# A change to a kernel

A Trainium2 kernel in raw Bass. Each change is traced through the code before it is run; then its result is given, and at the end why.

## The inputs

The reference program's inputs, by name, type and shape:

~~~text
x: float32 [32, 128, 512]
ctx_2048: float32 [32, 128, 512]
mask_Bx1xSxS2_ff0: float32 [32, 1, 128, 128]
L0_xattn_Wq: float32 [512, 512]
L0_xattn_bq: float32 [512]
L0_xattn_Wk: float32 [512, 128]
L0_xattn_bk: float32 [128]
L0_xattn_Wv: float32 [512, 128]
L0_xattn_bv: float32 [128]
L0_xattn_Wo: float32 [512, 512]
L0_xattn_bo: float32 [512]
L0_xattn_gamma: float32 [512]
L0_xattn_beta: float32 [512]
L1_xattn_ln1_w: float32 [512]
L1_xattn_ln1_b: float32 [512]
L1_xattn_ln2_w: float32 [512]
L1_xattn_ln2_b: float32 [512]
L1_xattn_maa_x: float32 [512]
L1_xattn_maa_w1: float32 [512, 160]
L1_xattn_maa_w2: float32 [5, 32, 512]
L1_xattn_maa_stack: float32 [5, 512]
L1_xattn_time_decay: float32 [512]
L1_xattn_decay_w1: float32 [512, 64]
L1_xattn_decay_w2: float32 [64, 512]
L1_xattn_faaaa: float32 [32, 16]
L1_xattn_Wr: float32 [512, 512]
L1_xattn_Wk: float32 [512, 512]
L1_xattn_Wv: float32 [512, 512]
L1_xattn_Wg: float32 [512, 512]
L1_xattn_Wo: float32 [512, 512]
L1_xattn_gn_w: float32 [512]
L1_xattn_gn_b: float32 [512]
L1_xattn_ffn_maa_k: float32 [512]
L1_xattn_ffn_maa_r: float32 [512]
L1_xattn_ffn_Wk: float32 [512, 512]
L1_xattn_ffn_Wr: float32 [512, 512]
L1_xattn_ffn_Wv: float32 [512, 512]
~~~

## The kernel

This version passes the check below. Parts that the changes do not touch are left out, as marked.

~~~python
from contextlib import ExitStack
import concourse.bass as bass
from concourse import mybir
P = 128
B, L, E = 32, 128, 512
NC = E // P
NB = 2
G = B // NB
T = NB * L
KVH, NH, HD = 8, 32, 16
GRP = NH // KVH
HC = P // HD
MAA, DEC = 32, 64
EPS0, EPS = 1e-6, 1e-5
# ... lines 15 to 20 stand in the diff
for _n, _w in (("bq", 4), ("bk", 1), ("ln1_w", 4), ("ln1_b", 4), ("ln2_w", 4), ("ln2_b", 4), ("maa_x", 4),
               ("maa", 20), ("td", 4), ("u", 4), ("gn_w", 4), ("gn_b", 4), ("mk", 4), ("mr", 4)):
    COLS[_n] = (sum(w for _, w in COLS.values()), _w)
NCOL = sum(w for _, w in COLS.values())
MIX = [1, 3, 0, 2, 4]
UNIT_D = [0, 4, 1, 5, 2, 6, 3, 7]
UNITS = NC * len(UNIT_D)
SLOTS = 6
SCORES = NB * 2 * NC
class Signal:
    def __init__(self, sem, per, by=1):
        self.sem, self.per, self.by = sem, per, by
    def after(self, g, n):
        return (g * self.per + n) * self.by
# ... lines 35 to 37 left out
        for key, bank in jobs:
# ... lines 39 to 41 left out
    def of(self, key):
        return self.place[key][0]
    def earlier(self, key, g):
        k, n = self.place[key]
        return g * self.uses[k] + n
    def through(self, key, g):
        return self.earlier(key, g) + 1
def due(value):
    return not isinstance(value, int) or value > 0
def ring(jobs, banks):
    return [(key, banks[n % len(banks)]) for n, key in enumerate(jobs)]
def attention_slots():
    slots = {}
# ... lines 55 to 63 stand in the diff
        if n % 4 == 3:
            k = n // 4
            at(s + 4, "values", k)
            if k % 2:
                at(s + 4, "gather", k // 2)
                at(s + 5, "project", k // 2)
                for name, after in (("norm0", 6), ("apply0", 7), ("affine0", 7), ("norm1", 9), ("apply1", 10)):
                    at(s + after, name, k // 2)
    s += 11
    at(s, "turn_n", 0), at(s, "turn_n", 1), at(s + 1, "shift", 0), at(s + 3, "low", 0)
# ... lines 74 to 80 stand in the diff
            ("B", "proj", 2), ("D", "turn_m", 0), ("D", "turn_m", 1), ("D", "shift2", 0), ("B", "mix", 4),
            ("B", "proj", 3), ("D", "ffn_k", 0), ("D", "ffn_k", 1), ("D", "ffn_r", 0), ("D", "ffn_r", 1),
            ("D", "ffn_v", 0), ("D", "ffn_v", 1), ("B", "keep", 0), ("B", "proj", 4)]
NO_PRODUCT = ("norm", "values", "gather", "norm0", "apply0", "affine0", "norm1", "apply1", "shift")
def x_jobs():
    a = [(s[0], s[1]) for slot in A_SLOTS for s in slot if s[0] not in NO_PRODUCT]
    b = []
    for sec, name, n in DB_STEPS:
        if sec == "B" and name == "mix":
            b += [("mix", 2 * n), ("mix", 2 * n + 1)]
        if sec == "B" and name == "proj":
            b += [("tdecay", 0)] if n == 0 else []
            b += [("proj", 2 * n), ("proj", 2 * n + 1)]
    return ring(a + b, [0, 1, 2, 4])
def y_jobs():
    c = [(("state_v", u), 5 + u % 2) for u in range(UNITS)] + [(("readout", h), 7) for h in range(NC)]
    d = [(name, n) for sec, name, n in DB_STEPS if sec == "D" and name not in ("groupnorm", "norm2", "apply2", "shift2")]
    return c + ring(d, [5, 6, 7])
def build(nc, x, ctx, mask, w, out):
    XB, YB = Banks(x_jobs()), Banks(y_jobs())
    ctxs = ExitStack()
    with ctxs:
        def sb(name, shape):
            return ctxs.enter_context(nc.sbuf_tensor(name, [P] + list(shape), F32))
        def sem(name):
            return ctxs.enter_context(nc.semaphore(name))
        wq, wk, wv, wo = sb("wq", [NC, E]), sb("wk", [NC, P]), sb("wv", [NC, P]), sb("wo", [NC, E])
        w1, w2s, dw1 = sb("w1", [NC, 5 * MAA]), sb("w2s", [E]), sb("dw1", [NC, DEC])
        low2 = sb("low2", [E])
        big = {n: sb(n, [NC, E]) for n in ("wr", "wkk", "wvv", "wg", "wo2", "fk", "fr", "fv")}
        rows = sb("rows", [3 * E + P])
        bo_r, gam_r, bet_r, bv_r = (rows[:, 0:E], rows[:, E:2 * E], rows[:, 2 * E:3 * E], rows[:, 3 * E:])
        cols = sb("cols", [NCOL])
# ... lines 114 to 120 stand in the diff
        bqn, bkm = sb("bqn", [NC]), sb("bkm", [2])
        def col(name, c):
            o = COLS[name][0] + c
            return cols[:, o:o + 1]
        xin, keep = sb("xin", [NB, E]), sb("keep", [NB, E])
        cin, nmask, s0 = sb("cin", [NB, E]), sb("nmask", [NB, L]), sb("s0", [NC, NB, HD])
        kbd, vpad = sb("kbd", [NB, KVH, L]), sb("vpad", [NB, KVH, 32])
        prev, prev2 = sb("prev", [NC, NB, 2]), sb("prev2", [NC, NB])
# ... lines 129 to 136 stand in the diff
        vs = sb("vs", [T])
        U = sb("shared", [8464])
        at = [0]
        def view(n, pattern=None, **k):
            ap = U[:, at[0]:at[0] + n]
            at[0] += n
            assert at[0] <= 8464
            return ap.rearrange(pattern, **k) if pattern else ap
        xT = view(NC * T, "p (c b t) -> p c b t", c=NC, b=NB)
        cT = view(NC * T, "p (c b t) -> p c b t", c=NC, b=NB)
        qT = view(NC * T, "p (c b t) -> p c b t", c=NC, b=NB)
        pr = view(4 * 4 * L, "p (s j t) -> p s j t", s=4, j=4)
        pT = view(4 * NC * L, "p (j c t) -> p j c t", j=4, c=NC)
        oT = view(NB * NC * L, "p (b c t) -> p b c t", b=NB, c=NC)
        at[0] = 0
        lnb = view(NB * E, "p (b e) -> p b e", b=NB)
        xnT = view(NC * NB * (L + 1), "p (c b t) -> p c b t", c=NC, b=NB)
# ... lines 154 to 156 left out
        mnT = view(NC * NB * (L + 1), "p (c b t) -> p c b t", c=NC, b=NB)
# ... lines 158 to 160 left out
        e1 = lnb.rearrange("p b e -> p (b e)").rearrange("p (c b t) -> p c b t", c=NC, b=NB)
        gth = e1
        kk = mnT.rearrange("p c b t -> p (c b t)")[:, 0:NC * T].rearrange("p (c b t) -> p c b t", c=NC, b=NB)
        stf = st.ap().rearrange("p s n -> p (s n)") if hasattr(st, "ap") else st[:].rearrange("p s n -> p (s n)")
        sq = stf[:, 0:NC * T].rearrange("p (c n) -> p c n", c=NC)
        ln2 = stf[:, 0:NB * E].rearrange("p (b e) -> p b e", b=NB)
        sx2 = stf[:, NC * T:2 * NC * T].rearrange("p (c b t) -> p c b t", c=NC, b=NB)
        bank = [ctxs.enter_context(nc.psum_tensor(f"bank{n}", [P, 512], F32)) for n in range(8)]
        filled = [sem(f"bank{n}_filled") for n in range(8)]
        emptied = [sem(f"bank{n}_emptied") for n in range(8)]
        loaded_w = [sem(f"loaded_w{n}") for n in range(4)]
# ... lines 172 to 188 left out
        rows2 = Signal(sem("prev_row_before_ln2"), 1)
        st_n = [Signal(sem(f"ln{n}_stats"), NB) for n in range(3)]
        ag_n = [Signal(sem(f"ln{n}_aggr"), NB) for n in range(3)]
        rs_n = [Signal(sem(f"ln{n}_var_eps"), NB) for n in range(3)]
        pw_n = [Signal(sem(f"ln{n}_rstd"), NB) for n in range(3)]
        ap_n = [Signal(sem(f"ln{n}_applied"), NB) for n in range(3)]
        gammad = Signal(sem("gamma_done"), NB)
        betad = Signal(sem("beta_done"), NB)
        shifted = Signal(sem("shifted"), 1)
# ... lines 198 to 203 stand in the diff
        first = Signal(sem("first_state"), UNITS)
        outer = Signal(sem("outer_done"), UNITS)
        scanned = Signal(sem("scan_done"), UNITS)
        weighed = Signal(sem("state_times_r"), UNITS)
        summed = Signal(sem("state_summed"), UNITS // 2)
        rk_done = Signal(sem("r_times_k"), NC)
        diag = Signal(sem("diag_done"), NC)
        squared = Signal(sem("squared"), 2)
        newton = Signal(sem("newton"), 11)
# ... lines 213 to 231 left out
        block = ctxs.enter_context(nc.Block())
        @block.sync
        def _(sp):
# ... lines 235 to 248 left out
            def load_s(g):
                if due(first.after(g, 0)):
                    sp.wait_ge(first.sem, first.after(g, 0))
                src = sg[g][:, 2 * E:2 * E + HD * E].rearrange("b (c p d) -> p c b d", c=NC, p=P)
# ... lines 253 to 258 left out
            def wload(n, dst, src):
                sp.dma_start(dst, src).then_inc(loaded_w[n], 16)
            load_c(0)
            wload(0, consts[:], w["consts"])
            wload(0, cols[:], w["columns"])
            wload(0, rows[:], w["rows"].to_broadcast([P, 3 * E + P]))
            sp.dma_start(xin[:], xg[0]).then_inc(loaded_x.sem, 16)
            for dst, n in ((wk, "wk"), (wv, "wv"), (wq, "wq"), (wo, "wo")):
                wload(1, dst[:], w[n].rearrange("(c p) n -> p c n", p=P))
            sp.dma_start(nmask[:], mg[0]).then_inc(loaded_m.sem, 16)
            wload(2, w1[:], w["w1"].rearrange("(c p) n -> p c n", p=P))
            wload(2, w2s[:], w["w2"][0:P, :])
            wload(2, low2[2 * MAA:3 * MAA, :], w["w2"][P:P + MAA, :])
            wload(2, low2[0:DEC, :], w["dw2"])
            wload(2, dw1[:], w["dw1"].rearrange("(c p) n -> p c n", p=P))
# ... lines 274 to 280 stand in the diff
            load_c(1)
            load_m(1)
            load_x(1)
            def turn(i):
                load_c(i + 2)
                load_m(i + 2)
                load_s(i + 1)
                store(i)
                load_x(i + 2)
            turn(0)
# ... lines 291 to 297 left out
        W_COUNT = [3 * 16, 4 * 16, 9 * 16, 6 * 16]
# ... lines 299 to 309 left out
        def _(pe):
            mm, tr = nc.tensor.matmul, nc.tensor.transpose
            def turn_x(g, b):
                if b == 0:
                    pe.wait_ge(loaded_x.sem, loaded_x.after(g, 1))
                bi = XB.of(("turn_x", b))
                ps = bank[bi]
                if due(XB.earlier(("turn_x", b), g)):
                    pe.wait_ge(emptied[bi], XB.earlier(("turn_x", b), g))
# ... lines 319 to 331 left out
            def key(g, _):
# ... lines 333 to 337 left out
                for c in range(NC):
                    last = mm(ps[:, 0:T], wk[:, c, :], cT[:, c], start=c == 0, stop=c == NC - 1)
                last.then_inc(filled[bi], 1)
            def value(g, _):
# ... lines 342 to 345 left out
                for b in range(NB):
                    for c in range(NC):
                        last = mm(ps[:, b * P:(b + 1) * P], cT[:, c, b, :], wv[:, c, :],
                                  start=c == 0, stop=c == NC - 1)
                last.then_inc(filled[bi], 1)
            def query(g, p):
                if p == 0:
                    pe.wait_ge(emptied[XB.of(("turn_x", 1))], XB.through(("turn_x", 1), g))
                bi = XB.of(("query", p))
                ps = bank[bi]
                if due(XB.earlier(("query", p), g)):
                    pe.wait_ge(emptied[bi], XB.earlier(("query", p), g))
                for q in range(2):
                    c = 2 * p + q
                    for e in range(NC):
                        last = mm(ps[:, q * T:(q + 1) * T], wq[:, e, c * P:(c + 1) * P], xT[:, e],
                                  start=e == 0, stop=e == NC - 1)
                last.then_inc(filled[bi], 1)
            def score(g, n):
# ... lines 365 to 367 left out
                if n in (0, 2):
                    pe.wait_ge(emptied[XB.of(("query", n // 2))], XB.through(("query", n // 2), g))
# ... lines 370 to 373 left out
                mm(ps[:], qT[:, c, b, :], kbd[:, b, 4 * half:4 * half + 4, :],
# ... lines 375 to 384 left out
            def values(g, k):
# ... lines 386 to 392 left out
                for j in (0, 2, 1, 3):
                    h = 4 * half + j
                    r = 32 * (h // 2)
                    last = mm(bank[3][r:r + 32, :], vpad[:, b, h, :], pT[:, j], start=h % 2 == 0, stop=h % 2 == 1)
                last.then_inc(valued.sem, 1)
            def project(g, b):
# ... lines 399 to 403 left out
                for c in range(NC):
                    last = mm(ps[:], oT[:, b, c, :], wo[:, c, :], start=c == 0, stop=c == NC - 1)
                last.then_inc(filled[bi], 1)
            A = dict(turn_x=turn_x, turn_c=turn_c, key=key, value=value, query=query, score=score,
                     turn_p=turn_p, values=values, project=project)
            def spread(g, u):
                h, d = u // 8, UNIT_D[u % 8]
                if u == 0:
                    pe.wait_ge(emptied[XB.of(("proj", 7))], XB.through(("proj", 7), g))
                bi = YB.of(("state_v", u))
                ps = bank[bi]
# ... lines 415 to 421 stand in the diff
                bi = YB.of(("readout", h))
                ps = bank[bi]
                if due(YB.earlier(("readout", h), g)):
                    pe.wait_ge(emptied[bi], YB.earlier(("readout", h), g))
                mm(ps[:, T:2 * T], ublk[:, h, :], rk[:, h % 2, :], start=True, stop=True).then_inc(filled[bi], 1)
            def reduce(g, q):
                m, h = q % 4, q // 4
                if m == 0:
                    bonus(g, h)
                pe.wait_ge(weighed.sem, weighed.after(g, 2 * q + 2))
                ps = bank[7]
                for u in (2 * q, 2 * q + 1):
                    for s in range(2):
                        d = UNIT_D[u % 8] + 8 * s
                        o = 24 - 8 * (d % 4)
                        last = mm(ps[32 * (d // 4):32 * (d // 4) + 32, 0:T], ebase[:, o:o + 32],
                                  st[:, u % SLOTS, s * T:(s + 1) * T], start=m == 0, stop=m == 3)
                last.then_inc(summed.sem, 1)
            def ca(gc, ga):
                if gc is None:
                    pe.wait_ge(loaded_w[0], W_COUNT[0])
                for s in range(CA_SLOTS):
                    if gc is not None and s < UNITS:
                        spread(gc, s)
                    if gc is not None and s >= 4 and s % 2 == 0 and (s - 4) // 2 < UNITS // 2:
                        reduce(gc, (s - 4) // 2)
                    if ga is not None and s < len(A_SLOTS):
                        for name, n in A_SLOTS[s]:
                            if gc is None and name == "key":
                                pe.wait_ge(loaded_w[1], W_COUNT[1])
                            if gc is None and name == "low":
                                pe.wait_ge(loaded_w[2], W_COUNT[2])
# ... lines 454 to 471 left out
            def low(g, _):
# ... lines 473 to 477 left out
                for c in range(NC):
                    mm(ps[:, 0:T], w1[:, c, 0:P], x5[:, 0, c], start=c == 0, stop=c == NC - 1)
                for c in range(NC):
                    last = mm(ps[64:96, T:2 * T], w1[:, c, P:P + MAA], x5[:, 0, c], start=c == 0, stop=c == NC - 1)
                last.then_inc(filled[bi], 1)
            def mix(g, k):
# ... lines 484 to 486 left out
                for p in range(2):
                    bi = XB.of(("mix", 2 * k + p))
                    ps = bank[bi]
                    if due(XB.earlier(("mix", 2 * k + p), g)):
                        pe.wait_ge(emptied[bi], XB.earlier(("mix", 2 * k + p), g))
                    for q in range(2):
                        c = 2 * p + q
                        if f < 4:
                            last = mm(ps[:, q * T:(q + 1) * T], w2s[:, c * P:(c + 1) * P], th[:, f, :],
                                      start=True, stop=True)
                        else:
                            last = mm(ps[:, q * T:(q + 1) * T], low2[64:96, c * P:(c + 1) * P], th5[64:96, :],
                                      start=True, stop=True)
                    last.then_inc(filled[bi], 1)
            def proj(g, k):
                pe.wait_ge(mixed.sem, mixed.after(g, 2 * k + 2))
                if k == 0:
# ... lines 504 to 507 left out
                    for c in range(NC):
                        last = mm(ps[0:DEC, 0:T], dw1[:, c, :], x5[:, 0, c], start=c == 0, stop=c == NC - 1)
                    last.then_inc(filled[bi], 1)
                    pe.wait_ge(emptied[XB.of(("tdecay", 0))], XB.through(("tdecay", 0), g))
                    for p in range(2):
                        bi = XB.of(("proj", p))
                        ps = bank[bi]
                        if due(XB.earlier(("proj", p), g)):
                            pe.wait_ge(emptied[bi], XB.earlier(("proj", p), g))
                        for q in range(2):
                            c = 2 * p + q
                            last = mm(ps[:, q * T:(q + 1) * T], low2[0:DEC, c * P:(c + 1) * P], dt[0:DEC, :],
# ... lines 520 to 523 left out
                for p in range(2):
                    bi = XB.of(("proj", 2 * k + p))
                    ps = bank[bi]
                    if due(XB.earlier(("proj", 2 * k + p), g)):
                        pe.wait_ge(emptied[bi], XB.earlier(("proj", 2 * k + p), g))
                    for q in range(2):
                        c = 2 * p + q
                        for e in range(NC):
                            last = mm(ps[:, q * T:(q + 1) * T], wt[:, e, c * P:(c + 1) * P], x5[:, k % 2, e],
                                      start=e == 0, stop=e == NC - 1)
                    last.then_inc(filled[bi], 1)
            def mean(g, p):
                pe.wait_ge(emptied[YB.of(("readout", 2 * p + 1))], YB.through(("readout", 2 * p + 1), g))
                bi = YB.of(("mean", p))
                ps = bank[bi]
                if due(YB.earlier(("mean", p), g)):
                    pe.wait_ge(emptied[bi], YB.earlier(("mean", p), g))
                for q in range(2):
                    last = mm(ps[:, q * T:(q + 1) * T], meanb, att[:, 2 * p + q, :], start=True, stop=True)
                last.then_inc(filled[bi], 1)
            def var(g, _):
                pe.wait_ge(squared.sem, squared.after(g, 2))
                bi = YB.of(("var", 0))
                ps = bank[bi]
                if due(YB.earlier(("var", 0), g)):
                    pe.wait_ge(emptied[bi], YB.earlier(("var", 0), g))
                for c in range(NC):
                    last = mm(ps[32 * c:32 * c + 32, 0:T], meanb[:, 0:32], sq[:, c, :], start=True, stop=True)
                last.then_inc(filled[bi], 1)
            def spread_rstd(g, p):
# ... lines 554 to 558 left out
                for q in range(2):
                    last = mm(ps[:, q * T:(q + 1) * T], bsel[:, 2 * p + q, :], dg[:, 0, :], start=True, stop=True)
                last.then_inc(filled[bi], 1)
            def out_(g, b):
# ... lines 563 to 567 left out
                for c in range(NC):
                    last = mm(ps[:], att[:, c, b * P:(b + 1) * P], big["wo2"][:, c, :], start=c == 0, stop=c == NC - 1)
# ... lines 570 to 582 left out
            def ffn_k(g, p):
# ... lines 584 to 588 left out
                for q in range(2):
                    c = 2 * p + q
                    for e in range(NC):
                        last = mm(ps[:, q * T:(q + 1) * T], big["fk"][:, e, c * P:(c + 1) * P], xk[:, e],
                                  start=e == 0, stop=e == NC - 1)
                last.then_inc(filled[bi], 1)
            def ffn_r(g, b):
# ... lines 596 to 600 left out
                for c in range(NC):
                    last = mm(ps[:], xr[:, c, b, :], big["fr"][:, c, :], start=c == 0, stop=c == NC - 1)
                last.then_inc(filled[bi], 1)
            def ffn_v(g, b):
# ... lines 605 to 608 left out
                    pe.wait_ge(emptied[bi], YB.earlier(("ffn_v", b), g))
                for c in range(NC):
                    last = mm(ps[:], kk[:, c, b, :], big["fv"][:, c, :], start=c == 0, stop=c == NC - 1)
                last.then_inc(filled[bi], 1)
            BD = dict(turn_n=turn_n, low=low, mix=mix, proj=proj, mean=mean, var=var, spread=spread_rstd, out=out_, turn_m=turn_m,
                      ffn_k=ffn_k, ffn_r=ffn_r, ffn_v=ffn_v)
            def db(gd, gb):
                for sec, name, n in DB_STEPS:
                    g = gd if sec == "D" else gb
                    if g is not None and name in BD:
# ... lines 619 to 624 stand in the diff
            fn = nc.scalar.activation
            def evac_turn(name, dst):
                def step(g, b):
                    if b == 0 and name == "turn_c":
                        if due(XB.through(("proj", 9), g - 1)):
                            act.wait_ge(emptied[XB.of(("proj", 9))], XB.through(("proj", 9), g - 1))
                        if due(final.after(g - 1, 0)):
                            act.wait_ge(final.sem, final.after(g - 1, 0))
                    bi = XB.of((name, b))
                    ps = bank[bi]
                    act.wait_ge(filled[bi], XB.through((name, b), g))
                    fn(dst[:, :, b, :], ps[:].rearrange("p (c t) -> p c t", c=NC), ACT.Copy).then_inc(emptied[bi], 1)
                return step
            def key(g, _):
# ... lines 639 to 643 left out
                for h in range(KVH):
                    r = slice(32 * (h // 2), 32 * (h // 2) + 32)
                    last = fn(kbd[r, :, h, :], ps[r, 0:T].rearrange("p (b t) -> p b t", b=NB), ACT.Identity,
                              bias=bkm[r, h % 2:h % 2 + 1], scale=parity[r, h % 2:h % 2 + 1])
                last.then_inc(emptied[bi], 1)
            def query(g, p):
                bi = XB.of(("query", p))
                ps = bank[bi]
                act.wait_ge(filled[bi], XB.through(("query", p), g))
                for q in range(2):
                    c = 2 * p + q
                    last = fn(qT[:, c], ps[:, q * T:(q + 1) * T].rearrange("p (b t) -> p b t", b=NB), ACT.Identity,
                              bias=bqn[:, c:c + 1], scale=-0.25)
                last.then_inc(emptied[bi], 1)
            def score(g, n):
                act.wait_ge(emptied[XB.of(("score", n))], XB.through(("score", n), g))
                for j in range(4):
                    last = fn(pr[:, n % 4, j, :], pr[:, n % 4, j, :], ACT.Exp, bias=least[:, n, j:j + 1], scale=-1.0,
                              accum_out=rsum[:, n, j:j + 1])
                last.then_inc(exped.sem, 1)
            def turn_p(g, n):
# ... lines 665 to 670 left out
                fn(pT[:, :, n % 4, :], ps[:].rearrange("p (j t) -> p j t", j=4), ACT.Copy).then_inc(emptied[bi], 1)
            def gather(g, b):
                act.wait_ge(valued.sem, valued.after(g, 2 * b + 2))
                fn(oT[:, b], bank[3][:].rearrange("p (c t) -> p c t", c=NC), ACT.Copy).then_inc(gathered.sem, 1)
            A = dict(turn_x=evac_turn("turn_x", xT), turn_c=evac_turn("turn_c", cT), key=key, query=query,
                     score=score, turn_p=turn_p, gather=gather)
            def ca(gc, ga):
                if gc is None:
                    act.wait_ge(zeroed, 1)
                    act.wait_ge(derived, 1)
                if ga is None:
# ... lines 682 to 690 left out
            def turn_n(g, p):
# ... lines 692 to 694 left out
                for q in range(2):
                    c = 2 * p + q
                    last = fn(xnT[:, c, :, 1:], halves(ps, q), ACT.Identity, bias=col("ln1_b", c),
                              scale=col("ln1_w", c))
                last.then_inc(emptied[bi], 1)
            def low(g, _):
# ... lines 701 to 703 left out
                for f in range(4):
                    r = slice(32 * f, 32 * f + 32)
                    fn(th[r, f, :], ps[r, 0:T], ACT.Tanh)
                fn(th5[64:96, :], ps[64:96, T:2 * T], ACT.Tanh).then_inc(emptied[bi], 1)
                act.wait_ge(emptied[XB.of(("low", 0))], XB.through(("low", 0), g))
                act.sem_inc(tanhed.sem, 1)
            def keep_x1(g, _):
# ... lines 711 to 713 left out
                for b in range(NB):
                    fn(keep[:, b, :], xin[:, b, :], ACT.Copy).then_inc(kept.sem, 1)
            def proj(g, k):
                if k == 0:
# ... lines 718 to 720 left out
                    fn(dt[0:DEC, :], ps[0:DEC, 0:T], ACT.Tanh).then_inc(emptied[bi], 1)
                    if due(YB.through(("readout", NC - 1), g - 1)):
                        act.wait_ge(emptied[YB.of(("readout", NC - 1))], YB.through(("readout", NC - 1), g - 1))
                for p in range(2):
                    bi = XB.of(("proj", 2 * k + p))
                    ps = bank[bi]
                    act.wait_ge(filled[bi], XB.through(("proj", 2 * k + p), g))
                    if k == 0:
                        for q in range(2):
                            last = fn(e1[:, 2 * p + q], halves(ps, q), ACT.Exp, bias=col("td", 2 * p + q))
                        last.then_inc(emptied[bi], 1)
# ... lines 732 to 744 stand in the diff
            def var(g, _):
                for p in range(2):
                    act.wait_ge(emptied[YB.of(("mean", p))], YB.through(("mean", p), g))
                    fn(sq[:, 2 * p:2 * p + 2, :], att[:, 2 * p:2 * p + 2, :], ACT.Square).then_inc(squared.sem, 1)
            def turn_m(g, p):
                bi = YB.of(("turn_m", p))
                ps = bank[bi]
                act.wait_ge(filled[bi], YB.through(("turn_m", p), g))
                for q in range(2):
                    c = 2 * p + q
                    last = fn(mnT[:, c, :, 1:], halves(ps, q), ACT.Identity, bias=col("ln2_b", c),
                              scale=col("ln2_w", c))
                last.then_inc(emptied[bi], 1)
            def ffn_k(g, p):
# ... lines 759 to 763 left out
                fn(v, ps[:], ACT.Relu).then_inc(emptied[bi], 1)
                act.wait_ge(emptied[YB.of(("ffn_k", p))], YB.through(("ffn_k", p), g))
                fn(v, v, ACT.Square).then_inc(ksq.sem, 1)
            def ffn_r(g, b):
# ... lines 768 to 770 left out
                fn(rr[:, b, :], ps[:], ACT.Tanh, scale=0.5).then_inc(emptied[bi], 1)
            BD = dict(turn_n=turn_n, low=low, keep=keep_x1, proj=proj, var=var, turn_m=turn_m, ffn_k=ffn_k,
                      ffn_r=ffn_r)
            def db(gd, gb):
                for sec, name, n in DB_STEPS:
                    g = gd if sec == "D" else gb
                    if g is not None and name in BD:
# ... lines 778 to 780 left out
        def _(pool):
            tt = nc.gpsimd.tensor_tensor
            def turn_x(g, b):
                pool.wait_ge(filled[XB.of(("turn_x", b))], XB.through(("turn_x", b), g))
                if b == 0:
                    pool.wait_ge(loaded_x.sem, loaded_x.after(g, 1))
                tt(xin[:, b, :], xin[:, b, :], bo_r, ALU.add).then_inc(biased.sem, 1)
            def negate(g):
                pool.wait_ge(loaded_m.sem, loaded_m.after(g, 1))
                stand(pool, "pool")
                nc.gpsimd.tensor_scalar(nmask[:], nmask[:], -1.0, 0.0, ALU.mult, ALU.add).then_inc(masked.sem, 1)
            def norm(g, n):
                pool.wait_ge(inverted.sem, inverted.after(g, n + 1))
                v = pr[:, n % 4]
                tt(v, v, rinv[:, n, :].unsqueeze(2).to_broadcast([P, 4, L]), ALU.mult).then_inc(normed.sem, 1)
            def first_state(g, u):
# ... lines 797 to 801 left out
                if u >= SLOTS:
                    pool.wait_ge(summed.sem, summed.after(g, (u - SLOTS) // 2 + 1))
                if u == 0 or u >= SLOTS:
                    stand(pool, "pool")
                dst = st[:, u % SLOTS, :].rearrange("p (d b t) -> p d b t", d=2, b=NB)[:, :, :, 0]
                src = s0[:, h, :, d:d + 9:8].rearrange("p b d -> p d b")
                nc.gpsimd.tensor_copy(dst, src).then_inc(first.sem, 1)
            def r_times_k(g, h):
                if h == 0:
                    pool.wait_ge(emptied[XB.of(("proj", 5))], XB.through(("proj", 5), g))
# ... lines 812 to 817 stand in the diff
                        first_state(gc, s)
                    if gc is not None and s < UNITS and s % 8 == 0:
                        r_times_k(gc, s // 8)
                    if ga is not None and s < len(A_SLOTS):
                        if s == 2:
                            negate(ga)
                        for name, n in A_SLOTS[s]:
                            if name == "turn_x":
                                turn_x(ga, n)
                            if name == "norm":
# ... lines 828 to 830 left out
            def affine0(g, b):
                pool.wait_ge(ap_n[0].sem, ap_n[0].after(g, b + 1))
                tt(xin[:, b, :], xin[:, b, :], gam_r, ALU.mult).then_inc(gammad.sem, 1)
                pool.wait_ge(gammad.sem, gammad.after(g, b + 1))
                tt(xin[:, b, :], xin[:, b, :], bet_r, ALU.add).then_inc(betad.sem, 1)
            def mix(g, k):
                for p in range(2):
                    pool.wait_ge(emptied[XB.of(("mix", 2 * k + p))], XB.through(("mix", 2 * k + p), g))
                    v = x5[:, k % 2, 2 * p:2 * p + 2]
                    tt(v, v, xnT[:, 2 * p:2 * p + 2, :, 1:], ALU.add).then_inc(mixed.sem, 1)
            def inverse_root(n):
                def step(g, b):
                    pool.wait_ge(rs_n[n].sem, rs_n[n].after(g, b + 1))
                    v = rstd[:, n, b:b + 1]
                    tt(v, v, mhalf[:, 0:1], ALU.pow).then_inc(pw_n[n].sem, 1)
                return step
            BD = dict(norm0=inverse_root(0), norm1=inverse_root(1), norm2=inverse_root(2), affine0=affine0, mix=mix)
            def db(gd, gb):
                for sec, name, n in DB_STEPS:
# ... lines 850 to 855 stand in the diff
            nc.gpsimd.memset(mhalf[:], -0.5)
            nc.gpsimd.memset(ws[:], 0.0).then_inc(zeroed, 1)
            pool.wait_ge(zeroed, 1)
            pool.wait_ge(loaded_w[0], W_COUNT[0])
            sections(pool, ca, db)
        @block.vector
        def _(dve):
            tt, ts, stt = nc.vector.tensor_tensor, nc.vector.tensor_scalar, nc.vector.scalar_tensor_tensor
            def key(g, _):
                dve.wait_ge(emptied[XB.of(("turn_c", 1))], XB.through(("turn_c", 1), g))
                nc.vector.tensor_copy(prev[:], cT[:, :, :, 0:2]).then_inc(rows_saved.sem, 1)
            def value(g, _):
# ... lines 868 to 872 left out
                pv = ps[:, 0:T].rearrange("p (b h q d) -> p b h q d", b=NB, q=2, d=HD)
                vp = vpad[:].rearrange("p b (h q) n -> p b h q n", q=2)
                bv = bv_r.rearrange("p (h q d) -> p h q d", q=2, d=HD)
                for q in range(2):
                    last = tt(vp[:, :, :, q, q * HD:(q + 1) * HD], pv[:, :, :, q, :], over(bv[:, :, q, :], NB, 1),
                              ALU.add)
                last.then_inc(emptied[bi], 1)
            def score(g, n):
                if n == 0:
                    dve.wait_ge(masked.sem, masked.after(g, 1))
                    if due(XB.through(("proj", 9), g - 1)):
                        dve.wait_ge(emptied[XB.of(("proj", 9))], XB.through(("proj", 9), g - 1))
# ... lines 885 to 892 left out
                for j in range(4):
                    last = nc.vector.tensor_tensor_reduce(pr[:, n % 4, j, :], ps[:, j * P:(j + 1) * P],
                                                          nmask[:, n // 8, :], 1.0, BIG, ALU.add, ALU.min,
# ... lines 896 to 900 left out
            def project(g, b):
# ... lines 902 to 905 left out
                tt(xin[:, b, :], ps[:], xin[:, b, :], ALU.add).then_inc(emptied[bi], 1)
            A = dict(key=key, value=value, score=score, norm=norm, project=project)
            def outer_(g, u):
                h = u // 8
                if u == 0:
                    dve.wait_ge(emptied[XB.of(("proj", 5))], XB.through(("proj", 5), g))
                    if due(final.after(g, 0)):
                        dve.wait_ge(final.sem, final.after(g, 0))
                if u >= SLOTS:
                    dve.wait_ge(summed.sem, summed.after(g, (u - SLOTS) // 2 + 1))
                bi = YB.of(("state_v", u))
                ps = bank[bi]
                dve.wait_ge(filled[bi], YB.through(("state_v", u), g))
                dst = st[:, u % SLOTS, :].rearrange("p (d b t) -> p d b t", d=2, b=NB)[:, :, :, 1:]
                src = ps[:].rearrange("p (d b t) -> p d b t", d=2, b=NB)[:, :, :, 0:L - 1]
                kv = kT[:, h, :].rearrange("p (b t) -> p b t", b=NB)[:, :, 0:L - 1]
                tt(dst, src, over(kv, 2, 1), ALU.mult).then_inc(emptied[bi], 1)
            def scan(g, u):
                h = u // 8
                if u % 16 == 0:
# ... lines 926 to 934 stand in the diff
                tt(v, v, over(rT[:, u // 8, :], 2, 1), ALU.mult).then_inc(weighed.sem, 1)
            def readout(g, h):
                bi = YB.of(("readout", h))
# ... lines 938 to 944 stand in the diff
                if ga is not None and gc is None:
                    dve.wait_ge(loaded_w[0], W_COUNT[0])
                    o = COLS["bq"][0]
                    ts(bqn[:], cols[:, o:o + NC], -0.25, None, ALU.mult)
                    ts(bkm[:], parity, col("bk", 0), None, ALU.mult)
                    for c in range(NC):
                        last = ts(ublk[:, c, :], headb, col("u", c), None, ALU.mult)
                    last.then_inc(derived, 1)
                    dve.wait_ge(zeroed, 1)
                for s in range(CA_SLOTS):
                    if gc is not None:
                        if s >= 11 and (s - 11) % 8 == 0:
                            readout(gc, (s - 11) // 8)
# ... lines 958 to 963 left out
                    if ga is not None and s < len(A_SLOTS):
# ... lines 965 to 969 left out
            def statistics(g, b, n, src, eps):
# ... lines 971 to 975 left out
                ts(rstd[:, n, b:b + 1], aggr[:, n, b, 1:2], eps, None, ALU.add).then_inc(rs_n[n].sem, 1)
            def apply_norm(g, b, n, src, dst):
                dve.wait_ge(pw_n[n].sem, pw_n[n].after(g, b + 1))
                ts(dst[:, b, :], src[:, b, :], aggr[:, n, b, 0:1], rstd[:, n, b:b + 1], ALU.subtract,
                   ALU.mult).then_inc(ap_n[n].sem, 1)
# ... lines 981 to 993 left out
            def shift(g, _):
                dve.wait_ge(emptied[XB.of(("turn_n", 1))], XB.through(("turn_n", 1), g))
                dve.wait_ge(rows_copied.sem, rows_copied.after(g, 1))
                tt(sx[:], xnT[:, :, :, 0:L], xnT[:, :, :, 1:], ALU.subtract).then_inc(shifted.sem, 1)
                dve.wait_ge(shifted.sem, shifted.after(g, 1))
                for c in range(NC):
                    stt(out=x5[:, 0, c], in0=sx[:, c], scalar=col("maa_x", c), in1=xnT[:, c, :, 1:],
                        op0=ALU.mult, op1=ALU.add).then_inc(mixed0.sem, 1)
            def mix(g, k):
# ... lines 1003 to 1007 left out
                elif k >= 3:
                    dve.wait_ge(filled[XB.of(("proj", 2 * k - 3))], XB.through(("proj", 2 * k - 3), g))
                for p in range(2):
                    bi = XB.of(("mix", 2 * k + p))
                    ps = bank[bi]
                    dve.wait_ge(filled[bi], XB.through(("mix", 2 * k + p), g))
                    for q in range(2):
                        c = 2 * p + q
                        last = stt(out=x5[:, k % 2, c], in0=ps[:, q * T:(q + 1) * T].rearrange(
                            "p (b t) -> p b t", b=NB), scalar=col("maa", f * NC + c), in1=sx[:, c],
                            op0=ALU.add, op1=ALU.mult)
                    last.then_inc(emptied[bi], 1)
            def keep_row(g, _):
# ... lines 1021 to 1026 stand in the diff
                    bi = XB.of(("proj", 2 * k + p))
                    ps = bank[bi]
                    dve.wait_ge(filled[bi], XB.through(("proj", 2 * k + p), g))
                    dve.wait_ge(gate_th.sem, gate_th.after(g, p + 1))
                    stt(out=gT[:, 2 * p:2 * p + 2, :], in0=gth[:, 2 * p:2 * p + 2].rearrange(
                        "p c b t -> p c (b t)"), scalar=1.0, in1=ps[:].rearrange("p (c n) -> p c n", c=2),
                        op0=ALU.add, op1=ALU.mult).then_inc(emptied[bi], 1)
            def mean(g, p):
                dve.wait_ge(emptied[YB.of(("readout", 2 * p + 1))], YB.through(("readout", 2 * p + 1), g))
                bi = YB.of(("mean", p))
                ps = bank[bi]
                dve.wait_ge(filled[bi], YB.through(("mean", p), g))
                v = att[:, 2 * p:2 * p + 2, :]
                tt(v, v, ps[:].rearrange("p (c n) -> p c n", c=2), ALU.subtract).then_inc(emptied[bi], 1)
            def var(g, _):
                y, h = dg[:, 0, :], dg[:, 1, :]
                bi = YB.of(("var", 0))
                ps = bank[bi]
                dve.wait_ge(filled[bi], YB.through(("var", 0), g))
                ts(vs[:], ps[:, 0:T], EPS, None, ALU.add).then_inc(emptied[bi], 1)
                dve.wait_ge(emptied[bi], YB.through(("var", 0), g))
                ts(h.bitcast(I32), vs[:].bitcast(I32), 1, None, ALU.logical_shift_right).then_inc(newton.sem, 1)
                dve.wait_ge(newton.sem, newton.after(g, 1))
                ts(y.bitcast(I32), h.bitcast(I32), -1.0, float(0x5F3759DF), ALU.mult, ALU.add).then_inc(newton.sem, 1)
                for n in range(3):
                    dve.wait_ge(newton.sem, newton.after(g, 3 * n + 2))
                    tt(h, y, y, ALU.mult).then_inc(newton.sem, 1)
                    dve.wait_ge(newton.sem, newton.after(g, 3 * n + 3))
                    stt(out=h, in0=h, scalar=-0.5, in1=vs[:], op0=ALU.mult, op1=ALU.mult).then_inc(newton.sem, 1)
                    dve.wait_ge(newton.sem, newton.after(g, 3 * n + 4))
                    stt(out=y, in0=h, scalar=1.5, in1=y, op0=ALU.add, op1=ALU.mult).then_inc(newton.sem, 1)
            def groupnorm(g, _):
                pair = [slice(0, 2), slice(2, 4)]
                for p in range(2):
# ... lines 1061 to 1063 left out
                    tt(att[:, pair[p], :], att[:, pair[p], :], ps[:].rearrange("p (c n) -> p c n", c=2),
                       ALU.mult).then_inc(emptied[bi], 1)
                for p in range(2):
                    dve.wait_ge(emptied[YB.of(("spread", p))], YB.through(("spread", p), g))
                    for c in (2 * p, 2 * p + 1):
                        last = ts(att[:, c, :], att[:, c, :], col("gn_w", c), col("gn_b", c), ALU.mult, ALU.add)
                    last.then_inc(gn_af.sem, 1)
                for p in range(2):
                    dve.wait_ge(gn_af.sem, gn_af.after(g, p + 1))
                    dve.wait_ge(emptied[XB.of(("proj", 8 + p))], XB.through(("proj", 8 + p), g))
                    stt(out=att[:, pair[p], :], in0=gT[:, pair[p], :], scalar=0.5, in1=att[:, pair[p], :],
                        op0=ALU.mult, op1=ALU.mult).then_inc(gated.sem, 1)
            def out_(g, b):
# ... lines 1077 to 1081 left out
                tt(keep[:, b, :], ps[:], keep[:, b, :], ALU.add).then_inc(emptied[bi], 1)
# ... lines 1083 to 1092 left out
            def shift2(g, _):
                dve.wait_ge(emptied[YB.of(("turn_m", 1))], YB.through(("turn_m", 1), g))
                dve.wait_ge(rows2.sem, rows2.after(g, 1))
                tt(sx2[:], mnT[:, :, :, 0:L], mnT[:, :, :, 1:], ALU.subtract).then_inc(shifted2.sem, 1)
                dve.wait_ge(shifted2.sem, shifted2.after(g, 1))
                for dst, name, sig in ((xk, "mk", mixk), (xr, "mr", mixr)):
                    for c in range(NC):
                        stt(out=dst[:, c], in0=sx2[:, c], scalar=col(name, c), in1=mnT[:, c, :, 1:],
                            op0=ALU.mult, op1=ALU.add).then_inc(sig.sem, 1)
            def ffn_v(g, b):
# ... lines 1103 to 1106 left out
                stt(out=rr[:, b, :], in0=rr[:, b, :], scalar=1.0, in1=ps[:], op0=ALU.add,
                    op1=ALU.mult).then_inc(emptied[bi], 1)
                dve.wait_ge(emptied[YB.of(("ffn_v", b))], YB.through(("ffn_v", b), g))
                stt(out=keep[:, b, :], in0=rr[:, b, :], scalar=0.5, in1=keep[:, b, :], op0=ALU.mult,
                    op1=ALU.add).then_inc(final.sem, 1)
            BD = dict(norm0=norm0, apply0=apply0, norm1=norm1, apply1=apply1, norm2=norm2, apply2=apply2, shift=shift, mix=mix, keep=keep_row, proj=proj, mean=mean, var=var, groupnorm=groupnorm,
                      out=out_, shift2=shift2, ffn_v=ffn_v)
            def db(gd, gb):
                for sec, name, n in DB_STEPS:
                    g = gd if sec == "D" else gb
                    if g is not None and name in BD:
                        BD[name](g, n)
            sections(dve, ca, db)
def kernel(**inputs):
# ... lines 1121 to 1128 left out
    def values_first(m):
        s = m.shape[:-1]
        return np.swapaxes(m.reshape(*s, NC, HC, HD), -1, -2).reshape(*s, E)
    def query_order(m):
        s = m.shape[:-1]
        return np.swapaxes(m.reshape(*s, KVH, GRP, HD), -3, -2).reshape(*s, E)
# ... lines 1135 to 1144 left out
    meanb = (p[:, None] % HC == p[None] % HC).astype(f) / f(HD)
    headb = (p[:, None] // HD == p[None] % HC).astype(f)
    parity = (p[:, None] // HD % 2 == np.arange(2)[None]).astype(f)
    ebase = (p[:, None] // HD == np.arange(56)[None] - 24).astype(f)
    consts = np.concatenate([ident, meanb, headb, parity, ebase], axis=1)
    sel = (p[:, None, None] == np.arange(HD)[None, :, None] * HC + p[None, None] // HD).astype(f)
    bsel = (p[:, None, None] == 32 * np.arange(NC)[None, :, None] + p[None, None] % HC).astype(f)
    host = {
        "x": a["x"], "ctx": a["ctx_2048"], "mask": a["mask_Bx1xSxS2_ff0"],
        "consts": consts, "columns": columns, "rows": rows, "sel": sel, "bsel": bsel,
# ... lines 1155 to 1165 left out
    out = nc.dram_tensor("out", (B, L, E), F32, kind="ExternalOutput").ap()
# ... lines 1167 to 1170 left out
~~~

## The check

Each version is built for the chip and then run in the instruction-level simulator with its race detector on. The run must end, and the outputs must be finite and agree with the reference within bounds. A version can fail by a data race, a semaphore race, a deadlock, NaN or inf, wrong values, a read of memory that it has not written, or a refusal by the build. The simulator fills memory that was never written with NaN and refuses most reads of bytes that still belong to an earlier tile.

## Change 1, to the kernel above

~~~diff
--- before.py
+++ after.py
@@ -15,6 +15,7 @@
 BIG = 3.4e38
 F32 = mybir.dt.float32
 I32 = mybir.dt.int32
+F32R = mybir.dt.float32r
 ALU = mybir.AluOpType
 ACT = mybir.ActivationFunctionType
 COLS = {}
@@ -55,9 +56,9 @@
     def at(s, *step):
         slots.setdefault(s, []).append(step)
     at(0, "turn_c", 0), at(0, "turn_c", 1), at(1, "key", 0), at(1, "value", 0)
-    at(2, "turn_x", 0), at(2, "turn_x", 1), at(3, "query", 0), at(3, "query", 1)
+    at(2, "turn_x", 0), at(2, "turn_x", 1), at(3, "query", 0), at(4, "query", 1)
     for n in range(SCORES):
-        s = 4 + 3 * n // 4
+        s = 5 + 3 * n // 4
         at(s, "score", n)
         at(s + 2, "norm", n)
         at(s + 3, "turn_p", n)
@@ -74,7 +75,7 @@
     return [slots.get(s, []) for s in range(max(slots) + 1)]
 A_SLOTS = attention_slots()
 CA_SLOTS = max(len(A_SLOTS), UNITS + 6)
-DB_STEPS = [("D", "mean", 0), ("D", "mean", 1), ("B", "mix", 0), ("D", "var", 0), ("B", "mix", 1),
+DB_STEPS = [("B", "mix", 0), ("D", "mean", 0), ("D", "mean", 1), ("B", "mix", 1), ("D", "var", 0),
             ("B", "proj", 0), ("D", "spread", 0), ("D", "spread", 1), ("D", "groupnorm", 0), ("B", "mix", 2),
             ("B", "proj", 1), ("D", "out", 0), ("D", "out", 1), ("D", "norm2", 0), ("D", "norm2", 1), ("D", "apply2", 0),
             ("D", "apply2", 1), ("B", "mix", 3),
@@ -114,7 +115,7 @@
         consts = sb("consts", [P + P + P + 2 + 56])
         ident, meanb, headb = consts[:, 0:P], consts[:, P:2 * P], consts[:, 2 * P:3 * P]
         parity, ebase = consts[:, 3 * P:3 * P + 2], consts[:, 3 * P + 2:3 * P + 58]
-        sel = sb("sel", [HD, P])
+        sel = ctxs.enter_context(nc.sbuf_tensor("sel", [P, HD, P], F32R))
         ublk = sb("ublk", [NC, P])
         bsel = sb("bsel", [NC, P])
         mhalf = sb("mhalf", [NB])
@@ -129,8 +130,10 @@
         least, rsum, rinv = sb("least", [SCORES, 4]), sb("rsum", [SCORES, 4]), sb("rinv", [SCORES, 4])
         stats, aggr, rstd = sb("stats", [3, NB, 6]), sb("aggr", [3, NB, 2]), sb("rstd", [3, NB])
         th, th5 = sb("th", [4, T]), sb("th5", [T])
-        rT, kT, vT, gT = sb("rT", [NC, T]), sb("kT", [NC, T]), sb("vT", [NC, T]), sb("gT", [NC, T])
-        ws = sb("ws", [NC, 2, NB, L])
+        rT, kT, gT = sb("rT", [NC, T]), sb("kT", [NC, T]), sb("gT", [NC, T])
+        v_hi = ctxs.enter_context(nc.sbuf_tensor("v_hi", [P, NC, T], F32R))
+        v_lo = ctxs.enter_context(nc.sbuf_tensor("v_lo", [P, NC, T], F32R))
+        ws = sb("ws", [NC, NB, L])
         st = sb("st", [SLOTS, 2 * T])
         rk, dg = sb("rk", [2, T]), sb("dg", [2, T])
         att = sb("att", [NC, T])
@@ -198,6 +201,9 @@
         mixed0 = Signal(sem("maa_x_mixed"), NC)
         tanhed = Signal(sem("low_tanh"), 1)
         mixed = Signal(sem("mix_done"), 10)
+        sel_ready = sem("sel_in_its_type")
+        v_rounded = Signal(sem("v_hi_done"), 2)
+        v_joined = Signal(sem("v_hi_plus_lo"), NC)
         decayed = Signal(sem("decay_done"), NC)
         kept = Signal(sem("x1_kept"), NB)
         gate_th = Signal(sem("gate_tanh"), 2)
@@ -274,7 +280,7 @@
             for n in ("wr", "wkk", "wvv", "wg"):
                 wload(2, big[n][:], w[n].rearrange("(c p) n -> p c n", p=P))
             load_s(0)
-            wload(3, sel[:], w["sel"])
+            wload(3, stf[:, 0:HD * P].rearrange("p (d n) -> p d n", d=HD), w["sel"])
             wload(3, bsel[:], w["bsel"])
             for n in ("wo2", "fk", "fr", "fv"):
                 wload(3, big[n][:], w[n].rearrange("(c p) n -> p c n", p=P))
@@ -415,7 +421,9 @@
                 if due(YB.earlier(("state_v", u), g)):
                     pe.wait_ge(emptied[bi], YB.earlier(("state_v", u), g))
                 for q in range(2):
-                    last = mm(ps[:, q * T:(q + 1) * T], sel[:, d + 8 * q, :], vT[:, h, :], start=True, stop=True)
+                    mm(ps[:, q * T:(q + 1) * T], sel[:, d + 8 * q, :], v_hi[:, h, :], start=True, stop=False)
+                    last = mm(ps[:, q * T:(q + 1) * T], sel[:, d + 8 * q, :], v_lo[:, h, :],
+                              start=False, stop=True)
                 last.then_inc(filled[bi], 1)
             def bonus(g, h):
                 pe.wait_ge(rk_done.sem, rk_done.after(g, h + 1))
@@ -619,6 +627,7 @@
                         BD[name](g, n)
                 if gd is None:
                     pe.wait_ge(loaded_w[3], W_COUNT[3])
+                    pe.wait_ge(sel_ready, 1)
             sections(pe, ca, db)
         @block.scalar
         def _(act):
@@ -732,13 +741,11 @@
                         act.wait_ge(emptied[XB.of(("proj", p))], XB.through(("proj", p), g))
                         for q in range(2):
                             c = 2 * p + q
-                            for s in range(2):
-                                last = fn(ws[:, c, s, :, 1:], e1[:, c, :, 0:L - 1], ACT.Exp, scale=-1.0)
-                            last.then_inc(decayed.sem, 1)
+                            fn(ws[:, c, :, 1:], e1[:, c, :, 0:L - 1], ACT.Exp, scale=-1.0).then_inc(decayed.sem, 1)
                     elif k < 4:
-                        dst = (rT, kT, vT)[k - 1]
+                        dst = (rT, kT, v_hi)[k - 1]
                         fn(dst[:, 2 * p:2 * p + 2, :], ps[:].rearrange("p (c n) -> p c n", c=2),
-                           ACT.Copy).then_inc(emptied[bi], 1)
+                           ACT.Copy).then_inc(v_rounded.sem if k == 3 else emptied[bi], 1)
                     else:
                         fn(gth[:, 2 * p:2 * p + 2].rearrange("p c b t -> p (c b t)"), ps[:], ACT.Tanh,
                            scale=0.5).then_inc(gate_th.sem, 1)
@@ -812,6 +819,12 @@
                 if h >= 2:
                     pool.wait_ge(filled[YB.of(("readout", h - 2))], YB.through(("readout", h - 2), g))
                 tt(rk[:, h % 2, :], rT[:, h, :], kT[:, h, :], ALU.mult).then_inc(rk_done.sem, 1)
+                if h == 0:
+                    pool.wait_ge(emptied[XB.of(("proj", 7))], XB.through(("proj", 7), g))
+                if h >= 2:
+                    pool.wait_ge(emptied[YB.of(("readout", h - 2))], YB.through(("readout", h - 2), g))
+                tt(dg[:, h % 2, :], v_hi[:, h, :].bitcast(F32), v_lo[:, h, :].bitcast(F32),
+                   ALU.add).then_inc(v_joined.sem, 1)
             def ca(gc, ga):
                 for s in range(CA_SLOTS):
                     if gc is not None and s < UNITS:
@@ -850,6 +863,10 @@
                     g = gd if sec == "D" else gb
                     if g is not None and name in BD:
                         BD[name](g, n)
+                if gd is None:
+                    pool.wait_ge(loaded_w[3], W_COUNT[3])
+                    nc.gpsimd.tensor_copy(sel[:], stf[:, 0:HD * P].rearrange("p (d n) -> p d n", d=HD)).then_inc(sel_ready, 1)
+                    pool.wait_ge(sel_ready, 1)
             nc.gpsimd.memset(kbd[:], 0.0)
             nc.gpsimd.memset(vpad[:], 0.0)
             nc.gpsimd.memset(th[:], 0.0)
@@ -926,9 +943,11 @@
                     dve.wait_ge(decayed.sem, decayed.after(g, 2 * (u // 16) + 2))
                 dve.wait_ge(emptied[YB.of(("state_v", u))], YB.through(("state_v", u), g))
                 dve.wait_ge(first.sem, first.after(g, u + 1))
-                v = st[:, u % SLOTS, :]
-                nc.vector.tensor_tensor_scan(v, ws[:, h].rearrange("p d b t -> p (d b t)"), v, 0.0,
-                                             ALU.mult, ALU.add).then_inc(scanned.sem, 1)
+                for s in range(2):
+                    v = st[:, u % SLOTS, s * T:(s + 1) * T]
+                    last = nc.vector.tensor_tensor_scan(v, ws[:, h].rearrange("p b t -> p (b t)"), v, 0.0,
+                                                        ALU.mult, ALU.add)
+                last.then_inc(scanned.sem, 1)
             def weigh(g, u):
                 dve.wait_ge(scanned.sem, scanned.after(g, u + 1))
                 v = st[:, u % SLOTS, :].rearrange("p (d n) -> p d n", d=2)
@@ -938,7 +957,8 @@
                 ps = bank[bi]
                 dve.wait_ge(filled[bi], YB.through(("readout", h), g))
                 dve.wait_ge(summed.sem, summed.after(g, 4 * h + 4))
-                tt(dg[:, h % 2, :], ps[:, T:2 * T], vT[:, h, :], ALU.mult).then_inc(diag.sem, 1)
+                dve.wait_ge(v_joined.sem, v_joined.after(g, h + 1))
+                tt(dg[:, h % 2, :], ps[:, T:2 * T], dg[:, h % 2, :], ALU.mult).then_inc(diag.sem, 1)
                 dve.wait_ge(diag.sem, diag.after(g, h + 1))
                 tt(att[:, h, :], ps[:, 0:T], dg[:, h % 2, :], ALU.add).then_inc(emptied[bi], 1)
             def ca(gc, ga):
@@ -1021,6 +1041,15 @@
                 dve.wait_ge(rows_saved.sem, rows_saved.after(g, 1))
                 nc.vector.tensor_copy(prev2[:], prev[:, :, :, 0]).then_inc(row_kept.sem, 1)
             def proj(g, k):
+                if k == 3:
+                    for p in range(2):
+                        bi = XB.of(("proj", 2 * k + p))
+                        ps = bank[bi]
+                        dve.wait_ge(filled[bi], XB.through(("proj", 2 * k + p), g))
+                        dve.wait_ge(v_rounded.sem, v_rounded.after(g, p + 1))
+                        pair = slice(2 * p, 2 * p + 2)
+                        tt(v_lo[:, pair, :], ps[:].rearrange("p (c n) -> p c n", c=2),
+                           v_hi[:, pair, :].bitcast(F32), ALU.subtract).then_inc(emptied[bi], 1)
                 if k < 4:
                     return
                 for p in range(2):
~~~

### Trace

1. Hunks in order.
- The dtype name `F32R` is added.
- `query 1` moves from slot 3 to slot 4, and the scores start at slot 5.
- `DB_STEPS` places `B mix 0` before `D mean`, and `B mix 1` before `D var`.
- `sel` becomes float32r at the same shape.
- `vT` becomes `v_hi` and `v_lo` (float32r), and `ws` loses its factor 2.
- New semaphores are `sel_ready`, `v_rounded` (2 per group) and `v_joined` (4).
- The `sel` DMA lands in `stf`.
- `spread` uses two matmuls per half.
- PE waits on `sel_ready`.
- ACT writes one decay per c, and `v_hi` for k = 3.
- Pool adds `v_hi + v_lo` into `dg`, and copies `stf` to `sel`.
- DVE scans in two halves, reads the joined `dg`, and computes `v_lo`.

2. Space. `vT` was 4*256*4 = 4096 bytes and `ws` was 8192. Now `v_hi` and `v_lo` take 8192 and `ws` takes 4096, so the sum is unchanged. `sel` keeps 16*128*4 bytes. Growth is nil apart from semaphores: three more, though the full list is left out.

3. Slots. In the A order, query 0 is in slot 3, query 1 in slot 4 and score 0 in slot 5. The job list still reads query 0, query 1, score 0, so the `ring` bank assignment is unchanged. The last score, n = 15, gives s = 5+11 = 16; then `s += 11` gives 27 and `low` sits at 30. `CA_SLOTS` stays max(31, 38) = 38. All A steps after the queries shift together on every engine.

4. `DB_STEPS`. Does the reorder change a bank ring? The B order is still mix0, mix1, proj0, ... and the D order is still mean0, mean1, var, .... XB uses banks 0, 1, 2, 4 and YB uses 5, 6, 7, so no bank moves. Every engine walks the same list, and each dependence still points forward: mean to ACT `var` (waits `emptied` mean), to PE `var` (waits `squared`), to DVE `var`. `mix 0` needs `low` results from the earlier `ca`, not `mean`. Some waits of `mix` (lines 1003 to 1007) are left out; the visible `elif k >= 3` branch relates only to B steps, whose order is kept.

5. Staging of `sel` in `st`. The view is 2048 of 6*512 = 3072 elements, so it fits. Who else touches those bytes before the copy? `sq`, `ln2` and `sx2` belong to D steps, absent while `gd is None`. The C users of `st` are `first_state` (Pool) and `outer_` (DVE). Pool copies after its DB loop, then waits `sel_ready`, so `first_state` of group 0 follows the read. `outer_` waits `filled` of `state_v`, filled by PE, and PE passed `pe.wait_ge(sel_ready, 1)` in the same first `db`. The copy itself waits `loaded_w[3]` at 6*16 = 96, and six loads use that semaphore: sel, bsel, wo2, fk, fr, fv. Only the full total is waited for, so the DMA page's warning about shared semaphores does not bite. The order of `sections` is not printed; the `gd is None` tail already carried PE's weight wait, and PE needs the same place.

6. Could that wait deadlock? The printed weight loads precede `turn(0)`; Pool's wait depends on the sync queue only. `load_s(0)` ahead of them waits only when `due(first.after(0, 0))`, and that value is 0, so it is skipped.

7. `spread`. For q = 0: hi with `start=True`, lo with `start=False`; then q = 1: hi, lo. The Trainium skill's PSUM page says a `first_mm` clears the bits of the whole bank. Does q = 1's start break q = 0? By then q = 0 has both terms, and clearing removes bits, not data. A hi0, hi1, lo0, lo1 order would lose the sum; the written order does not. Both operands are float32r, the output is fp32 in PSUM, and 512 columns fit a bank.

8. Producers of the float32r operands: `v_hi` by an ACT Copy, `v_lo` by a DVE subtract, `sel` by a Pool copy. Each output tile is declared float32r, so each is written in its type by a compute engine. The staging DMA goes fp32 to fp32, so no casting DMA arises on SP. `sel` holds 0 and 1. `v_lo` takes the PSUM value minus the rounded value, so hi plus lo restores nearly full precision. The subtract has one PSUM input, which VectorE allows; Pool's add reads SBUF only.

9. `proj 3` hand-off. ACT waits `filled`, reads the bank, and increments `v_rounded` instead of `emptied`. DVE waits `filled`, then `v_rounded.after(g, p + 1)`, then reads the same bank, so the two readers do not meet in one bank. DVE increments `emptied[bi]` once per p, as ACT did, so the counts hold: one per job. PE refills that bank only after this. Is the DVE step reached? `proj=proj` is in its `BD`, and at ("B","proj",3) DVE stands after `mix 4`, which needs only proj 5 filled. PE's proj 3 needs `mixed` 8, from Pool's mix 3. No cycle.

10. Readers of v. PE `spread` 0 waits `emptied` of proj 7; DVE raised it after proj 6's subtract and after both `v_rounded`. Overwrite in the next group: ACT writes `v_hi` after `emptied` of readout 3 of g-1, waited at k = 0. That readout waited `summed` 16, issued on PE after every spread, and `v_joined` 4, Pool's last read. `v_lo` is written by DVE itself, after the same waits in its order.

11. `dg`. Pool writes slot h%2. At h = 0 and 1 the last older users are D's `var` and PE's `spread` of the previous group. Pool's wait on proj 7 of g follows DVE's `groupnorm` in DVE order, and its product reads the `spread` bank; its wait lines 1061 to 1063 are left out. At h = 2, `emptied` of readout 0 comes from the last add reading `dg[:, 0]`. DVE then waits `v_joined` h+1 before the in-place multiply, and `diag` before the add.

12. Deadlock over that wait? Pool's h = 2 stands at slot 16 and needs DVE's readout 0 at slot 11, which needs `summed` 4: PE's reduce q = 3 at slot 10. h = 3: slot 24 against readout 1 at slot 19. Readout 3 at slot 35 needs Pool's h = 3 at slot 24. All point backwards.

13. Decay and scan. `ws[:, c, :, 1:]` takes [2, 127] from `e1`; column 0 stays at the memset zero, restarting each b in either half. Each half scans 256 elements with the same weights, matching the old doubled copy. `decayed` still counts 4 per group. `scanned` rises on the second scan; on the strict FIFO of VectorE the first precedes it. `weigh` waits it.

14. Weighing: no fault was found. The riskiest access is DVE's subtract on a bank ACT also reads, closed by `dve.wait_ge(v_rounded.sem, v_rounded.after(g, p + 1))`; next is the staged `sel`, closed by `sel_ready`. Remaining risk lies in the builder's view of float32r on Pool and DVE outputs. The forecast is a pass.

Verdict before the run: it passes the check (chance of passing: 84 in 100).

### Result

The version passed the check.

## Why change 1 passed

A near version failed with a data race:

~~~text
RaceCondition: Single-core race (core 0)
WRITE(st) without proper synchronization with prior op READ(st) which is Pool instruction #48, but this WRITE is only synchronized with Pool instructions through #43.
Prior Instruction I-3393 :  PL TensorCopy wait:S[loaded_w3]>=96 out=[dt.float32r@sel_set:[[2048, 128], [1, 2048]]] in=[dt.float32@st_set:[[3072, 128], [1, 2048]]]  update:S[sel_in_its_type]++1
Current Instruction I-3396 :  PL TensorCopy out=[dt.float32@st_set:[[3072, 128], [128, 4]]] in=[dt.float32@s0_set:[[128, 128], [8, 2], [16, 2]]]  update:S[first_state]++1
~~~

From that version to this one:

~~~diff
--- before.py
+++ after.py
@@ -867,4 +867,5 @@
                     pool.wait_ge(loaded_w[3], W_COUNT[3])
                     nc.gpsimd.tensor_copy(sel[:], stf[:, 0:HD * P].rearrange("p (d n) -> p d n", d=HD)).then_inc(sel_ready, 1)
+                    pool.wait_ge(sel_ready, 1)
             nc.gpsimd.memset(kbd[:], 0.0)
             nc.gpsimd.memset(vpad[:], 0.0)
~~~

The place most easily broken is the borrowed memory. `sel` now arrives in `stf`, which is `st` under another name, and Pool converts it with `nc.gpsimd.tensor_copy(sel[:], stf[:, 0:HD * P]...)`. Pool next uses those bytes in `first_state`, which writes columns of `st` slots. What keeps this right is `pool.wait_ge(sel_ready, 1)` directly after the copy.

The near version lacks only that line. Its message names the pair: I-3393, the copy reading `st_set`, and I-3396, the `first_state` write, which was synchronized with Pool only through #43 while the copy is #48. The deciding rule comes from the message: program order on Pool does not order a write after an earlier read of the same bytes. The GPSIMD page of the Trainium skill warns of a narrower case, a different core on the same partitions. Both accesses here span 128 partitions, likely the same core on each share, so that page does not show this pair harming a chip; not run there.

The other users of the borrowed bytes are covered too. DVE's `outer_` waits for a bank that PE fills only after `pe.wait_ge(sel_ready, 1)`, and the D steps using `stf` are absent while `gd is None`. Elsewhere, `v_rounded` orders DVE's subtract after ACT's read of the same bank, and both halves accumulate hi then lo before the next start.

The trace in hindsight. Step 5 decided it: it put Pool's copy, the `sel_ready` wait and `first_state` in order, the place where the near version failed. Step 9 is false where it says `mix 4` "needs only proj 5 filled": DVE's `mix` also waits for `filled` of mix 8 and mix 9, and lines 1003 to 1007 are unseen. Step 13 leans on strict FIFO for the first scan half being done when the second's increment is seen; the pass settles this for the simulator only. Steps 4, 5 and 11 touch left-out lines (`mix` waits, the order of `sections`, `groupnorm`). The doubt over float32r outputs on Pool and DVE is settled for this build. Step 5 is also incomplete where it gives the C users of `st` as `first_state` and `outer_`: DVE's `scan` and `weigh` and PE's `reduce` use it too, each behind waits that follow those two, so its conclusion stands. Space, slot and semaphore counts recount correctly.

To carry over. When a load is staged in a buffer that the same Pool queue later overwrites, check that a wait that covers the staging copy's completion, or an explicit drain, stands between that copy and the first overwrite.
